# A change to a kernel

A Trainium2 kernel in Tile for eight cores. Each change is traced through the code before it is run; then its result is given, and at the end why.

## The inputs

From the reference program:

~~~python
kernel_name = 'mk_audio_tower_d1_tok_audfeat1024_r4_910d22'
~~~

The reference program's inputs, by name, type and shape, before any split over the cores:

~~~text
x: bfloat16 [32, 250, 256]
L0_tok_ln_gamma: bfloat16 [512]
L0_tok_ln_beta: bfloat16 [512]
L0_tok_W: bfloat16 [256, 512]
L0_tok_b: bfloat16 [256]
L0_attn_W_q: bfloat16 [256, 256]
L0_attn_W_k: bfloat16 [256, 256]
L0_attn_W_v: bfloat16 [256, 256]
L0_attn_b_q: bfloat16 [256]
L0_attn_b_k: bfloat16 [256]
L0_attn_b_v: bfloat16 [256]
L0_ffn_shared_up: bfloat16 [1024, 256]
L0_ffn_shared_gate: bfloat16 [1024, 256]
L0_ffn_shared_down: bfloat16 [256, 1024]
L0_ffn_routed_up: bfloat16 [7, 1024, 256]
L0_ffn_routed_gate: bfloat16 [7, 1024, 256]
L0_ffn_routed_down: bfloat16 [7, 256, 1024]
L0_ffn_router_w: bfloat16 [7, 256]
~~~

## The kernel

This version passes the check below.

~~~python
from concourse import bass, mybir
from concourse.dve_ops import TENSOR_TENSOR_REDUCE
from concourse.masks import make_identity
F32 = mybir.dt.float32
BF = mybir.dt.bfloat16
F16 = mybir.dt.float16
I32 = mybir.dt.int32
ACT = mybir.ActivationFunctionType
ALU = mybir.AluOpType
AX = mybir.AxisListType
CORES = ("core_a", "core_b", "hbm")
NB, T, D, FI, E, DFF = 4, 125, 256, 512, 7, 1024
TOK = NB * T
SL = 2 * TOK
GROUP = [list(range(8))]
GROUPS = [[7], [0, 1], [2, 3, 4], [5, 6]]
def input_shard_spec():
    return {
        "x": (CORES, None, None),
        "L0_ffn_shared_gate": (CORES, None),
        "L0_ffn_shared_up": (CORES, None),
        "L0_ffn_shared_down": (None, CORES),
        "L0_ffn_routed_gate": (None, CORES, None),
        "L0_ffn_routed_up": (None, CORES, None),
        "L0_ffn_routed_down": (None, None, CORES),
    }
def two(ap):
    return ap.rearrange("p (j t) -> p j t", j=2)
def kernel(tc, ins, outs):
    nc = tc.nc
    with (
        tc.sbuf_pool(name="const", bufs=1) as cp,
        tc.sbuf_pool(name="work", bufs=2) as wp,
        tc.psum_pool(name="psum", bufs=1) as pp,
    ):
        k = Kernel(tc, nc, ins, outs[0], cp, wp, pp)
        with tc.manual_schedule(engines={nc.tensor.engine, nc.scalar.engine, nc.vector.engine}):
            with tc.sbuf_pool(name="early", bufs=1) as ep:
                k.front(ep)
                k.gather()
            with tc.sbuf_pool(name="late", bufs=1, reuse_waits="tile") as lp:
                k.ffn(lp)
class Kernel:
    def __init__(self, tc, nc, ins, out, cp, wp, pp):
        self.tc, self.nc, self.ins, self.out = tc, nc, ins, out
        self.cp, self.wp, self.pp = cp, wp, pp
    def bank(self, shape, dt, tag="g"):
        return self.pp.tile(shape, dt, name=tag, tag=tag, bufs=4 if tag == "g" else 2)
    def front(self, ep):
        nc, ins, cp, wp, tc = self.nc, self.ins, self.cp, self.wp, self.tc
        zero = ep.tile([128, 512], BF, name="zero")
        nc.vector.memset(zero[:], 0.0)
        xt = ep.tile([T, NB, FI], BF, name="xt")
        wtok = ep.tile([128, 2, FI], BF, name="wtok")
        for b in range(NB):
            nc.sync.dma_start(out=xt[:, b, :], in_=ins["x"][b].rearrange("(t r) c -> t (r c)", r=2))
        gb = cp.tile([8, 128], BF, name="gb")
        rows = cp.tile([16, 128], BF, name="rows")
        nc.scalar.dma_start(out=wtok[:], in_=ins["L0_tok_W"].rearrange("(k p) f -> p k f", p=128))
        nc.scalar.dma_start(out=gb[0:4, :], in_=ins["L0_tok_ln_gamma"].rearrange("(c p) -> c p", p=128))
        nc.scalar.dma_start(out=gb[4:8, :], in_=ins["L0_tok_ln_beta"].rearrange("(c p) -> c p", p=128))
        nc.scalar.preload_act_table_set("natural_log_exp_and_others")
        ident = self.ident = cp.tile([128, 128], BF, name="ident")
        make_identity(nc, ident[:])
        eps = cp.tile([128, 1], F32, name="eps")
        nc.gpsimd.memset(eps[:], 1e-5)
        ones = cp.tile([1, 128], BF, name="ones")
        nc.gpsimd.memset(ones[:], 1.0)
        btok = cp.tile([1, D], BF, name="btok")
        nc.gpsimd.dma_start(out=btok[:], in_=ins["L0_tok_b"].rearrange("(o d) -> o d", o=1))
        nc.gpsimd.dma_start(out=rows[0:2, :], in_=ins["L0_attn_b_q"].rearrange("(c p) -> c p", p=128))
        nc.gpsimd.dma_start(out=rows[2:16, :], in_=ins["L0_ffn_router_w"].rearrange("e (c p) -> (e c) p", p=128))
        bv = cp.tile([T, D], BF, name="bv")
        nc.gpsimd.dma_start(out=bv[:], in_=ins["L0_attn_b_v"].rearrange("(o d) -> o d", o=1).broadcast_to([T, D]))
        wq = ep.tile([128, 2, D], BF, name="wq")
        wk = ep.tile([128, 2, D], BF, name="wk")
        wv = ep.tile([128, 2, D], BF, name="wv")
        gn = ep.tile([128, 8, D], BF, name="gn")
        un = ep.tile([128, 8, D], BF, name="un")
        dn = ep.tile([128, 2, 8, 128], BF, name="dn")
        nc.sync.dma_start(out=gn[:, 7, :], in_=ins["L0_ffn_shared_gate"][:, :])
        nc.sync.dma_start(out=un[:, 7, :], in_=ins["L0_ffn_shared_up"][:, :])
        nc.sync.dma_start(out=dn[:, :, 7, :], in_=ins["L0_ffn_shared_down"].rearrange("(k p) f -> p k f", p=128))
        nc.sync.dma_start(out=wq[:], in_=ins["L0_attn_W_q"].rearrange("(k p) f -> p k f", p=128))
        nc.sync.dma_start(out=wk[:], in_=ins["L0_attn_W_k"].rearrange("(k p) f -> p k f", p=128))
        nc.sync.dma_start(out=wv[:], in_=ins["L0_attn_W_v"].rearrange("(k p) f -> p k f", p=128))
        for a, b in ((0, 2), (2, 7)):
            nc.sync.dma_start(out=gn[:, a:b, :], in_=ins["L0_ffn_routed_gate"][a:b].rearrange("e p h -> p e h"))
            nc.sync.dma_start(out=un[:, a:b, :], in_=ins["L0_ffn_routed_up"][a:b].rearrange("e p h -> p e h"))
            for k in range(2):
                nc.sync.dma_start(out=dn[:, k, a:b, :], in_=ins["L0_ffn_routed_down"][a:b, k * 128:(k + 1) * 128, :].rearrange("e p f -> p e f"))
        mine = self.mine = [ep.tile([128, len(g), 768], BF, name=f"mine{i}") for i, g in enumerate(GROUPS)]
        full = self.full = [cp.tile([128, 8, len(g), 768], BF, name=f"full{i}") for i, g in enumerate(GROUPS)]
        self.w = {e: full[i][:, :, j, :] for i, g in enumerate(GROUPS) for j, e in enumerate(g)}
        junk = self.pp.tile([128, 512], F32, name="junk", tag="acc1")
        def warm(n):
            for _ in range(n):
                nc.tensor.matmul(junk[:], zero[:, 0:128], zero[:], start=True, stop=True)
        halves = []
        def wtrans(e):
            i, j = next((i, g.index(e)) for i, g in enumerate(GROUPS) if e in g)
            p = self.pp.tile([128, 768], BF, name="wt", tag="acc0")
            for k in range(2):
                nc.tensor.transpose(p[:, k * 128:(k + 1) * 128], gn[:, e, k * 128:(k + 1) * 128], ident[:])
            for k in range(2):
                nc.tensor.transpose(p[:, 256 + k * 128:256 + (k + 1) * 128], un[:, e, k * 128:(k + 1) * 128], ident[:])
            for k in range(2):
                nc.tensor.transpose(p[:, 512 + k * 128:512 + (k + 1) * 128], dn[:, k, e, :], ident[:])
            for h in range(2):
                halves.append(lambda h=h: nc.scalar.copy(mine[i][:, j, h * 384:(h + 1) * 384], p[:, h * 384:(h + 1) * 384]))
        def evac(n=1):
            for _ in range(n):
                halves.pop(0)()
        def stats(src, mv, j, name):
            st = wp.tile([T, 6], F32, name=name + "st")
            nc.vector.bn_stats(st[:], src)
            return lambda: nc.vector.bn_aggr(mv[:, j, :], st[:])
        def rsqrt(mv, name):
            r = wp.tile([T, 2], F32, name=name + "rs")
            nc.scalar.activation(r[:], mv[:, :, 1], ACT.Ln, bias=eps[0:T, :])
            nc.scalar.activation(r[:], r[:], ACT.Exp, scale=-0.5)
            return r
        def normalise(dst, src, mv, r, j):
            nc.vector.tensor_scalar(dst, src, mv[:, j, 0:1], r[:, j:j + 1], ALU.subtract, ALU.mult)
        h1 = self.h2 = cp.tile([T, NB, D], F32, name="h1")
        hnT = ep.tile([128, 2, TOK], BF, name="hnT")
        xn = [ep.tile([T, 2, FI], BF, name=f"xn{g}") for g in range(2)]
        hn = [x[:, :, 0:D] for x in xn]
        xnT = [ep.tile([128, 4, 2, T], BF, name=f"xnT{g}") for g in range(2)]
        mv1 = [wp.tile([T, 2, 2], F32, name=f"mv1{g}") for g in range(2)]
        mv2 = [wp.tile([T, 2, 2], F32, name=f"mv2{g}") for g in range(2)]
        mv3 = [wp.tile([T, 2, 2], F32, name=f"mv3{g}") for g in range(2)]
        wtT = ep.tile([128, 4, D], BF, name="wtT")
        wtg = ep.tile([128, 4, D], BF, name="wtg")
        colf = cp.tile([128, 4], F32, name="colf")
        colb = cp.tile([128, 4], BF, name="colb")
        brow = cp.tile([1, D], BF, name="brow")
        S = [slice(2 * g * T, (2 * g + 2) * T) for g in range(2)]
        B2 = [slice(2 * g, 2 * g + 2) for g in range(2)]
        def x_transpose(g):
            p = self.bank([128, 4, 2, T + 1], BF)
            for j in range(2):
                for c in range(4):
                    nc.tensor.transpose(p[:, c, j, 0:T], xn[g][:, j, c * 128:(c + 1) * 128], ident[0:T, 0:T])
                (nc.scalar.copy if j else nc.vector.tensor_copy)(xnT[g][:, :, j, :], p[:, :, j, 0:T])
        def project(g):
            q = self.bank([T, 2, D], F32)
            for j in range(2):
                for c in range(4):
                    nc.tensor.matmul(q[:, j, :], xnT[g][:, c, j, :], wtg[:, c, :], start=(c == 0), stop=False)
                nc.tensor.matmul(q[:, j, :], ones[:, 0:T], brow[:], start=False, stop=True)
                nc.scalar.activation(h1[:, 2 * g + j, :], q[:, j, :], ACT.Relu)
        def hn_transpose(g):
            p = self.bank([128, 2, 2, T + 1], BF)
            for c in range(2):
                for j in range(2):
                    nc.tensor.transpose(p[:, c, j, 0:T], hn[g][:, j, c * 128:(c + 1) * 128], ident[0:T, 0:T])
            nc.vector.tensor_copy(two(hnT[:, 0, S[g]]), p[:, 0, :, 0:T])
            nc.scalar.copy(two(hnT[:, 1, S[g]]), p[:, 1, :, 0:T])
        qT = ep.tile([128, 2, TOK], BF, name="qT")
        kT = ep.tile([128, 2, TOK], BF, name="kT")
        bqs = cp.tile([128, 2], BF, name="bqs")
        rwt = cp.tile([128, 14], BF, name="rwt")
        self.rw = rwt[:].rearrange("p (e c) -> p c e", c=2)
        vt = ep.tile([T, NB, D], BF, name="vt")
        pe = ep.tile([T, NB, T], BF, name="pe")
        peT = ep.tile([T, NB, T], BF, name="peT")
        nmax = cp.tile([T, NB], F32, name="nmax")
        rinv = cp.tile([T, NB], F32, name="rinv")
        onec = cp.tile([128, 1], BF, name="onec")
        nc.gpsimd.memset(onec[:], 1.0)
        hn3 = self.hn3 = cp.tile([T, NB, D], F16, name="hn3")
        hn3T = self.hn3T = cp.tile([128, 2, TOK], BF, name="hn3T")
        ident16 = self.ident16 = cp.tile([128, 128], F16, name="ident16")
        nc.gpsimd.tensor_copy(ident16[:], ident[:])
        def qk(g):
            pk = self.bank([128, 2, 2 * T], F32)
            pq = self.bank([128, 2, 2 * T], F32)
            for p, w in ((pk, wk), (pq, wq)):
                for m in range(2):
                    for k in range(2):
                        nc.tensor.matmul(p[:, m, :], w[:, k, m * 128:(m + 1) * 128], hnT[:, k, S[g]], start=(k == 0), stop=(k == 1))
            nc.scalar.copy(kT[:, :, S[g]], pk[:])
            nc.vector.tensor_scalar(qT[:, :, S[g]], pq[:], 0.0625, None, ALU.mult)
        def values(g):
            p = self.bank([T, 2, D], F32, "m")
            for j in range(2):
                b = 2 * g + j
                for k in range(2):
                    nc.tensor.matmul(p[:, j, :], hnT[:, k, b * T:(b + 1) * T], wv[:, k, :], start=(k == 0), stop=(k == 1))
            return lambda: nc.scalar.copy(vt[:, B2[g], :], p[:])
        def scores(g):
            sp = self.bank([T, 2, T], F32)
            for j in range(2):
                b = 2 * g + j
                kb = slice(b * T, (b + 1) * T)
                for k in range(2):
                    nc.tensor.matmul(sp[:, j, :], bqs[:, k:k + 1].broadcast_to([128, T]), kT[:, k, kb], start=(k == 0), stop=False)
                for k in range(2):
                    nc.tensor.matmul(sp[:, j, :], qT[:, k, kb], kT[:, k, kb], start=False, stop=(k == 1))
            nc.vector.tensor_reduce(nmax[:, B2[g]], sp[:], axis=AX.X, op=ALU.max, negate=True)
            for j in range(2):
                b = 2 * g + j
                nc.scalar.activation(pe[:, b, :], sp[:, j, :], ACT.Exp, bias=nmax[:, b:b + 1])
        def probs(g):
            p = self.bank([T, 2, T + 1], BF)
            for j in range(2):
                nc.tensor.transpose(p[:, j, 0:T], pe[:, 2 * g + j, :], ident[0:T, 0:T])
            nc.vector.tensor_copy(peT[:, B2[g], :], p[:, :, 0:T])
        def attend(g):
            z = self.bank([T, 2], F32, "m")
            p = self.bank([T, 2, D], F32)
            for j in range(2):
                nc.tensor.matmul(z[:, j:j + 1], peT[:, 2 * g + j, :], onec[0:T, :], start=True, stop=True)
            nc.vector.reciprocal(rinv[:, B2[g]], z[:])
            for j in range(2):
                b = 2 * g + j
                nc.tensor.matmul(p[:, j, :], peT[:, b, :], vt[:, b, :], start=True, stop=True)
            fs = []
            for j in range(2):
                b = 2 * g + j
                nc.vector.scalar_tensor_tensor(h1[:, b, :], p[:, j, :], rinv[:, b:b + 1], h1[:, b, :], ALU.mult, ALU.add)
            for j in range(2):
                fs.append(stats(h1[:, 2 * g + j, :], mv3[g], j, "c"))
            for f in fs:
                f()
            return rsqrt(mv3[g], "c")
        def ln3(g, r):
            for j in range(2):
                b = 2 * g + j
                normalise(hn3[:, b, :], h1[:, b, :], mv3[g], r, j)
        def hn3_transpose(g):
            p = self.bank([128, 2, 2, T + 1], F16)
            for j in range(2):
                for c in range(2):
                    nc.tensor.transpose(p[:, c, j, 0:T], hn3[:, 2 * g + j, c * 128:(c + 1) * 128], ident16[0:T, 0:T])
            nc.vector.tensor_copy(two(hn3T[:, 0, S[g]]), p[:, 0, :, 0:T])
            nc.scalar.copy(two(hn3T[:, 1, S[g]]), p[:, 1, :, 0:T])
        warm(5)
        wp2 = []
        for h in range(2):
            p = self.bank([128, 2, D], BF)
            for c in range(2):
                for k in range(2):
                    nc.tensor.transpose(p[:, c, k * 128:(k + 1) * 128], wtok[:, k, (2 * h + c) * 128:(2 * h + c + 1) * 128], ident[:])
            wp2.append(p)
        rp = self.bank([128, 8], BF, "m")
        nc.tensor.transpose(rp[:], gb[:], ident[0:8, 0:8])
        a0 = stats(xt[:, 0, :], mv1[0], 0, "a")
        a1 = stats(xt[:, 1, :], mv1[0], 1, "a")
        a0()
        a1()
        nc.scalar.copy(wtT[:, 0:2, :], wp2[0][:])
        r = rsqrt(mv1[0], "a")
        a0 = stats(xt[:, 2, :], mv1[1], 0, "a")
        nc.vector.tensor_copy(colf[:], rp[:, 0:4])
        nc.vector.tensor_copy(colb[:], rp[:, 4:8])
        a0()
        for j in range(2):
            normalise(xn[0][:, j, :], xt[:, j, :], mv1[0], r, j)
        stats(xt[:, 3, :], mv1[1], 1, "a")()
        nc.scalar.copy(wtT[:, 2:4, :], wp2[1][:])
        for c in range(2):
            nc.scalar.activation(wtg[:, c, :], wtT[:, c, :], ACT.Copy, scale=colf[:, c:c + 1])
        for c in range(2, 4):
            nc.gpsimd.tensor_scalar(wtg[:, c, :], wtT[:, c, :], colf[:, c:c + 1], None, ALU.mult)
        warm(2)
        x_transpose(0)
        bp = self.bank([1, D], F32, "m")
        nc.tensor.matmul(bp[:], ones[:, 0:1], btok[:], start=True, stop=False)
        for c in range(4):
            nc.tensor.matmul(bp[:], colb[:, c:c + 1], wtT[:, c, :], start=False, stop=(c == 3))
        r = rsqrt(mv1[1], "a")
        nc.scalar.copy(brow[:], bp[:])
        for j in range(2):
            normalise(xn[1][:, j, :], xt[:, 2 + j, :], mv1[1], r, j)
        wtrans(7)
        project(0)
        x_transpose(1)
        evac(2)
        rp = self.bank([128, 16], BF, "m")
        nc.tensor.transpose(rp[:], rows[:], ident[0:16, 0:16])
        a0 = stats(h1[:, 0, :], mv2[0], 0, "b")
        a1 = stats(h1[:, 1, :], mv2[0], 1, "b")
        a0()
        a1()
        nc.vector.tensor_scalar(bqs[:], rp[:, 0:2], 0.0625, None, ALU.mult)
        nc.vector.tensor_copy(rwt[:], rp[:, 2:16])
        project(1)
        r = rsqrt(mv2[0], "b")
        for j in range(2):
            normalise(hn[0][:, j, :], h1[:, j, :], mv2[0], r, j)
        a0 = stats(h1[:, 2, :], mv2[1], 0, "b")
        a1 = stats(h1[:, 3, :], mv2[1], 1, "b")
        wtrans(0)
        hn_transpose(0)
        a0()
        a1()
        r = rsqrt(mv2[1], "b")
        evac(2)
        for j in range(2):
            normalise(hn[1][:, j, :], h1[:, 2 + j, :], mv2[1], r, j)
        qk(0)
        v0 = values(0)
        for b in range(NB):
            nc.gpsimd.tensor_add(h1[:, b, :], h1[:, b, :], bv[:])
        hn_transpose(1)
        v0()
        scores(0)
        wtrans(1)
        qk(1)
        probs(0)
        v1 = values(1)
        evac(2)
        scores(1)
        v1()
        r = attend(0)
        wtrans(2)
        probs(1)
        ln3(0, r)
        evac(2)
        r = attend(1)
        hn3_transpose(0)
        wtrans(3)
        nc.scalar.preload_act_table_set("silu_and_others")
        ln3(1, r)
        hn3_transpose(1)
        evac(2)
        self.wtrans, self.evac = wtrans, evac
    def gather(self):
        tc, mine, full = self.tc, self.mine, self.full
        self.router()
        for e in range(4, E):
            self.wtrans(e)
            self.evac(2)
        with tc.collective(replica_groups=GROUP, shared_outs=[f[:] for f in full], sems=len(GROUPS)) as cc:
            for i in range(len(GROUPS)):
                cc.remote_dma_broadcast_einops(full[i][:], mine[i][:], remote_sem=cc.sems[i], repeat="R p e f -> S p R e f")
            for i in range(len(GROUPS)):
                cc.wait_inc(cc.sems[i], 16, acquire=[full[i][:]])
    def router(self):
        nc, cp = self.nc, self.cp
        lp = self.bank([T, NB, E], F32, "m")
        for b in range(NB):
            for k in range(2):
                nc.tensor.matmul(lp[:, b, :], self.hn3T[:, k, b * T:(b + 1) * T], self.rw[:, k, :], start=(k == 0), stop=(k == 1))
        iot = cp.tile([T, 2, NB, E], F32, name="iot")
        nc.gpsimd.iota(iot[:], pattern=[[0, 2], [0, NB], [1, E]], base=0, channel_multiplier=0, allow_small_or_imprecise_dtypes=True)
        lg = cp.tile([T, NB, 8], F32, name="lg")
        nc.gpsimd.memset(lg[:, :, E:], -3.0e38)
        nc.vector.tensor_copy(lg[:, :, 0:E], lp[:])
        mx = cp.tile([T, NB, 8], F32, name="mx")
        ix = cp.tile([T, NB, 8], mybir.dt.uint32, name="ix")
        for b in range(NB):
            nc.vector.max(mx[:, b, :], lg[:, b, :])
        for b in range(NB):
            nc.vector.max_index(ix[:, b, :], mx[:, b, :], lg[:, b, :])
        top = ix[:, :, 0:2].rearrange("p b i -> p i b").unsqueeze(3).broadcast_to([T, 2, NB, E])
        oh = self.oh = cp.tile([T, 2, NB, E], F32, name="oh")
        lt = cp.tile([T, 2, NB, E], F32, name="lt")
        mk = self.mk = cp.tile([T, NB, E], BF, name="mk")
        cm = self.cm = cp.tile([T, NB, E], BF, name="cm")
        nc.vector.tensor_tensor(oh[:], iot[:], top, ALU.is_equal)
        nc.vector.tensor_tensor(lt[:], iot[:], top, ALU.is_gt)
        nc.vector.tensor_tensor(mk[:], oh[:, 0], oh[:, 1], ALU.add)
        nc.vector.tensor_tensor(cm[:], lt[:, 0], lt[:, 1], ALU.add)
        ld = self.ld = cp.tile([T, NB, E], F32, name="ld")
        nc.vector.tensor_tensor(ld[:], lg[:, :, 0:E], mx[:, :, 0:1].broadcast_to([T, NB, E]), ALU.subtract)
        self.th = cp.tile([T, NB, E], F32, name="th")
    def slots_pe(self):
        nc = self.nc
        mk, cm = self.mk, self.cm
        sl = self.sl = self.bank([T, NB, E], F32, "m")
        nc.tensor.matmul(sl[:], self.upper[0:T, 0:T], mk[:], start=True, stop=False)
        for b in range(3):
            nc.tensor.matmul(sl[:, b + 1:, :], self.allone[0:T, 0:T], mk[:, b:b + 1, :].broadcast_to([T, 3 - b, E]), start=False, stop=False, skip_group_check=True)
        for b in range(NB):
            nc.tensor.matmul(sl[:], self.allone[0:T, 0:T], cm[:, b:b + 1, :].broadcast_to([T, NB, E]), start=False, stop=(b == 3))
        cn = self.cn = self.bank([T, 2, E], F32, "m")
        for i, src in enumerate((mk, cm)):
            for b in range(NB):
                nc.tensor.matmul(cn[:, i, :], self.allone[0:T, 0:T], src[:, b, :], start=(b == 0), stop=(b == 3))
    def ffn(self, lp):
        tc, nc, cp, wp, pp = self.tc, self.nc, self.cp, self.wp, self.pp
        allone = self.allone = cp.tile([128, 128], BF, name="allone")
        nc.gpsimd.memset(allone[:], 1.0)
        upper = self.upper = cp.tile([128, 128], BF, name="upper")
        nc.gpsimd.affine_select(upper[:], allone[:], pattern=[[1, 128]], compare_op=ALU.is_gt, fill=0.0, base=0, channel_multiplier=-1)
        slots16 = cp.tile([T, SL], F16, name="slots16")
        nc.gpsimd.iota(slots16[:], pattern=[[1, SL]], base=0, channel_multiplier=0, allow_small_or_imprecise_dtypes=True)
        slotid = cp.tile([T, 8], F32, name="slotid")
        nc.gpsimd.iota(slotid[:], pattern=[[T, 8]], base=0, channel_multiplier=1, allow_small_or_imprecise_dtypes=True)
        xg = cp.tile([128, 2, SL + TOK], BF, name="xg")
        nc.gpsimd.memset(xg[:, :, SL:], 0.0)
        yt = [cp.tile([128, 2, TOK], BF, name=f"yt{i}") for i in range(2)]
        for t in yt:
            nc.gpsimd.memset(t[:], 0.0)
        acc = [pp.tile([T, 2, D], F32, name=f"acc{g}", tag=f"acc{g}") for g in range(2)]
        P = cp.tile([T, NB, SL], F16, name="P")
        sb = cp.tile([T, 2, TOK], F16, name="sb")
        s12 = cp.tile([T, 2, NB], F32, name="s12")
        s16 = cp.tile([T, 2, NB], F16, name="s16")
        cnt = cp.tile([1, 2, 8], I32, name="cnt")
        rng = cp.tile([T, 2, E], F32, name="rng")
        hbufs = [cp.tile([128, 8, TOK], BF, name="hs0"), lp.tile([128, 8, TOK], BF, name="hs1")]
        def slots_dve():
            nc.vector.memset(cnt[:], 1)
            tmp = cp.tile([T, 2, NB, E], F32, name="tmp")
            nc.vector.tensor_tensor(tmp[:], self.oh[:], self.sl[:].unsqueeze(1).broadcast_to([T, 2, NB, E]), ALU.mult)
            nc.vector.reduce_sum(s12[:], tmp[:], axis=AX.X)
            nc.vector.tensor_copy(s16[:], s12[:])
            nc.vector.tensor_scalar(cnt[:, 0, 0:E], self.cn[0:1, 0, :], 1.0, None, ALU.max)
            nc.vector.tensor_copy(cnt[:, 1, 0:E], self.cn[0:1, 1, :])
            nc.vector.tensor_copy(rng[:, 0, :], self.cn[:, 1, :])
            nc.vector.tensor_tensor(rng[:, 1, :], self.cn[:, 0, :], rng[:, 0, :], ALU.add)
        pq = [wp.tile([T, TOK], F16, name=f"pq{i}", bufs=1) for i in range(2)]
        def build_p(h, b):
            c = slice(h * TOK, (h + 1) * TOK)
            q = pq[b % 2]
            nc.vector.tensor_scalar(q[:], slots16[:, c], s12[:, 0, b:b + 1], None, ALU.is_equal)
            nc.vector.tensor_scalar(P[:, b, c], slots16[:, c], s12[:, 1, b:b + 1], None, ALU.is_equal)
            if b % 2:
                for x in (b - 1, b):
                    nc.vector.tensor_tensor(P[:, x, c], P[:, x, c], pq[x % 2][:], ALU.add)
        def bcast_slots():
            for i in range(2):
                p = self.bank([T, NB, T], F32, "m")
                for b in range(NB):
                    nc.tensor.matmul(p[:, b, :], s16[:, i, b:b + 1].broadcast_to([T, T]), self.ident16[0:T, 0:T], start=True, stop=True)
                nc.scalar.copy(sb[:, i, :], p[:].rearrange("p b t -> p (b t)"))
        def dispatch(h):
            for d in range(2):
                p = self.bank([128, TOK], F32, "m")
                for b in range(NB):
                    nc.tensor.matmul(p[:], self.hn3[:, b, d * 128:(d + 1) * 128], P[:, b, h * TOK:(h + 1) * TOK], start=(b == 0), stop=(b == 3))
                nc.scalar.copy(xg[:, d, h * TOK:(h + 1) * TOK], p[:])
        w = self.w[7]
        hs = hbufs[0]
        def sgate(r):
            g = self.bank([128, TOK], F32)
            u = self.bank([128, TOK], F32)
            for k in range(2):
                nc.tensor.matmul(g[:], w[:, r, k * 128:(k + 1) * 128], self.hn3T[:, k, :], start=(k == 0), stop=(k == 1))
            for k in range(2):
                nc.tensor.matmul(u[:], w[:, r, 256 + k * 128:256 + (k + 1) * 128], self.hn3T[:, k, :], start=(k == 0), stop=(k == 1))
            s = wp.tile([128, TOK], BF, name="s")
            v = wp.tile([128, TOK], BF, name="v")
            nc.scalar.activation(s[:], g[:], ACT.Silu)
            nc.scalar.copy(v[:], u[:])
            nc.vector.tensor_tensor(hs[:, r, :], s[:], v[:], ALU.mult)
        def sdown(r):
            for b in range(NB):
                nc.tensor.matmul(acc[b // 2][:, b % 2, :], hs[:, r, b * T:(b + 1) * T], w[:, r, 512:768],
                                 start=(r == 0 and b % 2 == 0), stop=False, skip_group_check=True)
        why = "counts and offsets of a 500-token top-2 dispatch, clamped to at least 1 when written"
        def load_regs(eng, row, lo, hi):
            return nc.values_load_multi_w_load_instructions(
                cnt[0:1, row, :], engines=[eng.engine], min_val=lo, max_val=hi, skip_runtime_bounds_check_because=why)[1]
        def widths(eng):
            ns = load_regs(eng, 0, 1, TOK)
            for i in range(0, 8, 4):
                eng.move_shape([eng.shape_register(e) for e in range(i, i + 4)], [[(1, ns[e]), (1, 1), (1, 1), (1, 1)] for e in range(i, i + 4)])
        pieces = [(h, b) for h in range(2) for b in range(NB)]
        for r in range(10):
            if r < 8:
                sgate(r)
            if r == 0:
                nc.scalar.activation(self.th[:], self.ld[:], ACT.Tanh, scale=0.5)
            if r == 1:
                self.slots_pe()
                slots_dve()
            if r >= 1 and pieces:
                build_p(*pieces.pop(0))
            if r == 3:
                bcast_slots()
            if r == 4:
                widths(nc.tensor)
            if r == 5:
                widths(nc.scalar)
            if r == 6:
                dispatch(0)
            if r >= 2:
                sdown(r - 2)
        widths(nc.vector)
        offv = load_regs(nc.vector, 1, 0, SL)
        def dyn(eng, e, ap):
            return ap.shape_from_register(eng.shape_register(e))
        def slot_weights():
            ex = cp.tile([T, NB, E], F32, name="ex")
            den = cp.tile([T, NB, E], F32, name="den")
            nc.vector.tensor_scalar(den[:], self.th[:], -1.0, 1.0, ALU.mult, ALU.add)
            nc.vector.reciprocal(den[:], den[:])
            nc.vector.scalar_tensor_tensor(ex[:], self.th[:], 1.0, den[:], ALU.add, ALU.mult)
            zs = cp.tile([T, NB], F32, name="zs")
            ts = cp.tile([T, NB], F32, name="ts")
            nc.vector.reduce_sum(zs[:], ex[:], axis=AX.X)
            nc.vector.tensor_tensor(ex[:], ex[:], self.mk[:], ALU.mult)
            nc.vector.reduce_sum(ts[:], ex[:], axis=AX.X)
            nc.vector.scalar_tensor_tensor(ts[:], zs[:], 1e-9, ts[:], ALU.mult, ALU.add)
            nc.vector.reciprocal(ts[:], ts[:])
            W = cp.tile([T, NB, E], F16, name="W")
            nc.vector.tensor_tensor(W[:], ex[:], ts[:].unsqueeze(2).broadcast_to([T, NB, E]), ALU.mult)
            em = cp.tile([T, 8, E], F32, name="em")
            em2 = cp.tile([T, 8, E], F32, name="em2")
            sid = slotid[:].unsqueeze(2).broadcast_to([T, 8, E])
            nc.vector.tensor_tensor(em[:], sid, rng[:, 0:1, :].broadcast_to([T, 8, E]), ALU.is_ge)
            nc.vector.tensor_tensor(em2[:], sid, rng[:, 1:2, :].broadcast_to([T, 8, E]), ALU.is_lt)
            nc.vector.tensor_tensor(em[:], em[:], em2[:], ALU.mult)
            p = self.bank([T, 8, E], F32)
            for s in range(8):
                for b in range(NB):
                    nc.tensor.matmul(p[:, s, :], P[:, b, s * T:(s + 1) * T], W[:, b, :], start=(b == 0), stop=(b == 3))
            ws = cp.tile([T, 8], F32, name="ws")
            nc.vector.tensor_tensor(em[:], p[:], em[:], ALU.mult)
            nc.vector.reduce_sum(ws[:], em[:], axis=AX.X)
            return ws
        ya = lp.tile([128, 2, SL + TOK], BF, name="ya")
        ys = lp.tile([T, 8, D], BF, name="ys")
        cs = lp.tile([T, 8, TOK], BF, name="cs")
        cs_ops = []
        for s in range(8):
            q = lp.tile([T, TOK], BF, name="cq", bufs=2)
            cs_ops.append(lambda s=s, q=q: nc.vector.tensor_scalar(q[:], sb[:, 0, :], slotid[:, s:s + 1], None, ALU.is_equal))
            cs_ops.append(lambda s=s: nc.vector.tensor_scalar(cs[:, s, :], sb[:, 1, :], slotid[:, s:s + 1], None, ALU.is_equal))
            cs_ops.append(lambda s=s, q=q: nc.vector.tensor_tensor(cs[:, s, :], cs[:, s, :], q[:], ALU.add))
        xes, hss, ms = {}, {}, {}
        def fetch(e):
            xes[e] = wp.tile([128, 2, TOK], BF, name="xe")
            nc.vector.tensor_copy(xes[e][:], xg[:, :, 0:TOK] if e == 0 else xg[:, :, bass.ds(offv[e], TOK)])
        def rgate(e, r):
            pe = lambda ap: dyn(nc.tensor, e, ap)
            w, x = self.w[e], xes[e]
            if r == 0:
                hss[e] = hbufs[(e + 1) % 2]
            g = self.bank([128, TOK], F32)
            u = self.bank([128, TOK], F32)
            for k in range(2):
                nc.tensor.matmul(pe(g[:]), w[:, r, k * 128:(k + 1) * 128], pe(x[:, k, :]), start=(k == 0), stop=(k == 1))
            for k in range(2):
                nc.tensor.matmul(pe(u[:]), w[:, r, 256 + k * 128:256 + (k + 1) * 128], pe(x[:, k, :]), start=(k == 0), stop=(k == 1))
            s = wp.tile([128, TOK], BF, name="s")
            nc.scalar.activation(dyn(nc.scalar, e, s[:]), dyn(nc.scalar, e, g[:]), ACT.Silu)
            dv = lambda ap: dyn(nc.vector, e, ap)
            nc.vector.custom_op(TENSOR_TENSOR_REDUCE, out=dv(hss[e][:, r, :]), in0=dv(u[:]), in1=dv(s[:]), s0=0.0, s1=1.0)
        def rdown(e, r):
            pe = lambda ap: dyn(nc.tensor, e, ap)
            w = self.w[e]
            if r == 0:
                ms[e] = [self.bank([128, TOK], F32, "m") for c in range(2)]
            for c in range(2):
                nc.tensor.matmul(pe(ms[e][c][:]), w[:, r, 512 + c * 128:512 + (c + 1) * 128], pe(hss[e][:, r, :]), start=(r == 0), stop=(r == 7))
            if r == 7:
                y = yt[e % 2]
                for c in range(2):
                    nc.scalar.activation(dyn(nc.scalar, e, y[:, c, :]), dyn(nc.scalar, e, ms[e][c][:]), ACT.Copy)
                nc.vector.tensor_copy(ya[:, :, bass.ds(offv[e], TOK)], y[:])
        fetch(0)
        dispatch(1)
        pending = []
        for e in range(E):
            for r in range(8):
                rgate(e, r)
                if (e, r) == (0, 2):
                    fetch(1)
                if r == 2 and 1 <= e < E - 1:
                    fetch(e + 1)
                if (e, r) == (2, 0):
                    ws = slot_weights()
                if cs_ops and r % 2 and e >= 1:
                    cs_ops.pop(0)()
                pending.append((e, r))
                while len(pending) > (3 if pending[0][1] == 0 else 2):
                    rdown(*pending.pop(0))
        for x in pending:
            rdown(*x)
        for op in cs_ops:
            op()
        for s in range(8):
            p = self.bank([T, D], BF)
            for c in range(2):
                nc.tensor.transpose(p[:, c * 128:(c + 1) * 128], ya[:, c, s * T:(s + 1) * T], self.ident[:])
            if s % 2:
                nc.vector.tensor_scalar(ys[:, s, :], p[:], ws[:, s:s + 1], None, ALU.mult)
            else:
                nc.scalar.activation(ys[:, s, :], p[:], ACT.Copy, scale=ws[:, s:s + 1])
        fin = [lp.tile([T, 2, D], BF, name=f"fin{g}") for g in range(2)]
        allf = [lp.tile([T, 8, 2, D], BF, name=f"allf{g}") for g in range(2)]
        for g in range(2):
            for s in range(8):
                for j in range(2):
                    b = 2 * g + j
                    nc.tensor.matmul(acc[g][:, j, :], cs[:, s, b * T:(b + 1) * T], ys[:, s, :], start=False, stop=(s == 7), skip_group_check=True)
            nc.vector.tensor_tensor(fin[g][:], acc[g][:], self.h2[:, 2 * g:2 * g + 2, :], ALU.add)
        with tc.collective(replica_groups=GROUP, shared_outs=[a[:] for a in allf], sems=2) as cc:
            for g in range(2):
                cc.remote_dma_broadcast_einops(allf[g][:], fin[g][:], remote_sem=cc.sems[g], repeat="R p b f -> S p R b f")
            for g in range(2):
                cc.wait_inc(cc.sems[g], 16, acquire=[allf[g][:]])
        o = self.out.rearrange("(r g b) t d -> g t r b d", r=8, g=2)
        for g in range(2):
            for r in range(8):
                (nc.sync if r % 2 else nc.scalar).dma_start(out=o[g][:, r], in_=allf[g][:, r])
~~~

## The check

Each version is built for the chip and then run in the instruction-level simulator with its race detector on. The run must end, and the outputs must be finite and agree with the reference within bounds. A version can fail by a data race, a semaphore race, a deadlock, NaN or inf, wrong values, a read of memory that it has not written, or a refusal by the build. The simulator fills memory that was never written with NaN and refuses most reads of bytes that still belong to an earlier tile. Tile gives a tile its slot at its first write; tiles of one tag take their slots in the order in which the code first writes them, while other ready work may be reordered; a deadlock over slots is found when the kernel is built.

## Change 1, to the kernel above

~~~diff
--- before.py
+++ after.py
@@ -34,10 +34,9 @@
         tc.psum_pool(name="psum", bufs=1) as pp,
     ):
         k = Kernel(tc, nc, ins, outs[0], cp, wp, pp)
-        with tc.manual_schedule(engines={nc.tensor.engine, nc.scalar.engine, nc.vector.engine}):
+        with tc.manual_schedule(engines={nc.tensor.engine, nc.scalar.engine, nc.vector.engine, nc.gpsimd.engine}):
             with tc.sbuf_pool(name="early", bufs=1) as ep:
                 k.front(ep)
-                k.gather()
             with tc.sbuf_pool(name="late", bufs=1, reuse_waits="tile") as lp:
                 k.ffn(lp)
 class Kernel:
@@ -56,9 +55,9 @@
             nc.sync.dma_start(out=xt[:, b, :], in_=ins["x"][b].rearrange("(t r) c -> t (r c)", r=2))
         gb = cp.tile([8, 128], BF, name="gb")
         rows = cp.tile([16, 128], BF, name="rows")
-        nc.scalar.dma_start(out=wtok[:], in_=ins["L0_tok_W"].rearrange("(k p) f -> p k f", p=128))
         nc.scalar.dma_start(out=gb[0:4, :], in_=ins["L0_tok_ln_gamma"].rearrange("(c p) -> c p", p=128))
         nc.scalar.dma_start(out=gb[4:8, :], in_=ins["L0_tok_ln_beta"].rearrange("(c p) -> c p", p=128))
+        nc.scalar.dma_start(out=wtok[:], in_=ins["L0_tok_W"].rearrange("(k p) f -> p k f", p=128))
         nc.scalar.preload_act_table_set("natural_log_exp_and_others")
         ident = self.ident = cp.tile([128, 128], BF, name="ident")
         make_identity(nc, ident[:])
@@ -92,14 +91,17 @@
         mine = self.mine = [ep.tile([128, len(g), 768], BF, name=f"mine{i}") for i, g in enumerate(GROUPS)]
         full = self.full = [cp.tile([128, 8, len(g), 768], BF, name=f"full{i}") for i, g in enumerate(GROUPS)]
         self.w = {e: full[i][:, :, j, :] for i, g in enumerate(GROUPS) for j, e in enumerate(g)}
-        junk = self.pp.tile([128, 512], F32, name="junk", tag="acc1")
+        self.nw = 0
         def warm(n):
+            junk = self.pp.tile([128, 512], F32, name="junk", tag=f"acc{self.nw % 2}")
+            self.nw += 1
             for _ in range(n):
                 nc.tensor.matmul(junk[:], zero[:, 0:128], zero[:], start=True, stop=True)
         halves = []
         def wtrans(e):
             i, j = next((i, g.index(e)) for i, g in enumerate(GROUPS) if e in g)
-            p = self.pp.tile([128, 768], BF, name="wt", tag="acc0")
+            p = self.pp.tile([128, 768], BF, name="wt", tag=f"acc{self.nw % 2}")
+            self.nw += 1
             for k in range(2):
                 nc.tensor.transpose(p[:, k * 128:(k + 1) * 128], gn[:, e, k * 128:(k + 1) * 128], ident[:])
             for k in range(2):
@@ -236,36 +238,36 @@
                     nc.tensor.transpose(p[:, c, j, 0:T], hn3[:, 2 * g + j, c * 128:(c + 1) * 128], ident16[0:T, 0:T])
             nc.vector.tensor_copy(two(hn3T[:, 0, S[g]]), p[:, 0, :, 0:T])
             nc.scalar.copy(two(hn3T[:, 1, S[g]]), p[:, 1, :, 0:T])
-        warm(5)
-        wp2 = []
+        gather = tc.collective(replica_groups=GROUP, shared_outs=[f[:] for f in full], sems=len(GROUPS))
+        cc = gather.__enter__()
+        def send(i):
+            cc.remote_dma_broadcast_einops(full[i][:], mine[i][:], remote_sem=cc.sems[i], repeat="R p e f -> S p R e f")
+        warm(6)
+        rp = self.bank([128, 8], BF, "m")
+        nc.tensor.transpose(rp[:], gb[:], ident[0:8, 0:8])
+        warm(2)
+        a0 = stats(xt[:, 0, :], mv1[0], 0, "a")
+        a1 = stats(xt[:, 1, :], mv1[0], 1, "a")
+        a0()
+        nc.vector.tensor_copy(colf[:], rp[:, 0:4])
+        a1()
+        r = rsqrt(mv1[0], "a")
+        a0 = stats(xt[:, 2, :], mv1[1], 0, "a")
+        nc.vector.tensor_copy(colb[:], rp[:, 4:8])
+        a0()
+        for j in range(2):
+            normalise(xn[0][:, j, :], xt[:, j, :], mv1[0], r, j)
         for h in range(2):
             p = self.bank([128, 2, D], BF)
             for c in range(2):
                 for k in range(2):
                     nc.tensor.transpose(p[:, c, k * 128:(k + 1) * 128], wtok[:, k, (2 * h + c) * 128:(2 * h + c + 1) * 128], ident[:])
-            wp2.append(p)
-        rp = self.bank([128, 8], BF, "m")
-        nc.tensor.transpose(rp[:], gb[:], ident[0:8, 0:8])
-        a0 = stats(xt[:, 0, :], mv1[0], 0, "a")
-        a1 = stats(xt[:, 1, :], mv1[0], 1, "a")
-        a0()
+            nc.scalar.copy(wtT[:, 2 * h:2 * h + 2, :], p[:])
+        a1 = stats(xt[:, 3, :], mv1[1], 1, "a")
         a1()
-        nc.scalar.copy(wtT[:, 0:2, :], wp2[0][:])
-        r = rsqrt(mv1[0], "a")
-        a0 = stats(xt[:, 2, :], mv1[1], 0, "a")
-        nc.vector.tensor_copy(colf[:], rp[:, 0:4])
-        nc.vector.tensor_copy(colb[:], rp[:, 4:8])
-        a0()
-        for j in range(2):
-            normalise(xn[0][:, j, :], xt[:, j, :], mv1[0], r, j)
-        stats(xt[:, 3, :], mv1[1], 1, "a")()
-        nc.scalar.copy(wtT[:, 2:4, :], wp2[1][:])
-        for c in range(2):
-            nc.scalar.activation(wtg[:, c, :], wtT[:, c, :], ACT.Copy, scale=colf[:, c:c + 1])
-        for c in range(2, 4):
-            nc.gpsimd.tensor_scalar(wtg[:, c, :], wtT[:, c, :], colf[:, c:c + 1], None, ALU.mult)
-        warm(2)
         x_transpose(0)
+        for c in range(4):
+            (nc.vector if c % 2 else nc.gpsimd).tensor_scalar(wtg[:, c, :], wtT[:, c, :], colf[:, c:c + 1], None, ALU.mult)
         bp = self.bank([1, D], F32, "m")
         nc.tensor.matmul(bp[:], ones[:, 0:1], btok[:], start=True, stop=False)
         for c in range(4):
@@ -276,28 +278,32 @@
             normalise(xn[1][:, j, :], xt[:, 2 + j, :], mv1[1], r, j)
         wtrans(7)
         project(0)
+        evac(1)
         x_transpose(1)
-        evac(2)
+        evac(1)
+        send(0)
         rp = self.bank([128, 16], BF, "m")
         nc.tensor.transpose(rp[:], rows[:], ident[0:16, 0:16])
         a0 = stats(h1[:, 0, :], mv2[0], 0, "b")
         a1 = stats(h1[:, 1, :], mv2[0], 1, "b")
         a0()
         a1()
-        nc.vector.tensor_scalar(bqs[:], rp[:, 0:2], 0.0625, None, ALU.mult)
-        nc.vector.tensor_copy(rwt[:], rp[:, 2:16])
+        wtrans(0)
         project(1)
         r = rsqrt(mv2[0], "b")
         for j in range(2):
             normalise(hn[0][:, j, :], h1[:, j, :], mv2[0], r, j)
         a0 = stats(h1[:, 2, :], mv2[1], 0, "b")
         a1 = stats(h1[:, 3, :], mv2[1], 1, "b")
-        wtrans(0)
+        warm(2)
         hn_transpose(0)
+        evac(1)
         a0()
         a1()
         r = rsqrt(mv2[1], "b")
-        evac(2)
+        nc.vector.tensor_scalar(bqs[:], rp[:, 0:2], 0.0625, None, ALU.mult)
+        nc.vector.tensor_copy(rwt[:], rp[:, 2:16])
+        evac(1)
         for j in range(2):
             normalise(hn[1][:, j, :], h1[:, 2 + j, :], mv2[1], r, j)
         qk(0)
@@ -305,39 +311,40 @@
         for b in range(NB):
             nc.gpsimd.tensor_add(h1[:, b, :], h1[:, b, :], bv[:])
         hn_transpose(1)
+        wtrans(1)
         v0()
         scores(0)
-        wtrans(1)
+        evac(2)
+        send(1)
         qk(1)
         probs(0)
         v1 = values(1)
-        evac(2)
+        wtrans(2)
         scores(1)
         v1()
         r = attend(0)
-        wtrans(2)
+        evac(1)
+        wtrans(3)
         probs(1)
+        evac(1)
         ln3(0, r)
+        wtrans(4)
         evac(2)
         r = attend(1)
+        wtrans(5)
         hn3_transpose(0)
-        wtrans(3)
+        wtrans(6)
+        evac(2)
         nc.scalar.preload_act_table_set("silu_and_others")
         ln3(1, r)
         hn3_transpose(1)
-        evac(2)
-        self.wtrans, self.evac = wtrans, evac
-    def gather(self):
-        tc, mine, full = self.tc, self.mine, self.full
         self.router()
-        for e in range(4, E):
-            self.wtrans(e)
-            self.evac(2)
-        with tc.collective(replica_groups=GROUP, shared_outs=[f[:] for f in full], sems=len(GROUPS)) as cc:
-            for i in range(len(GROUPS)):
-                cc.remote_dma_broadcast_einops(full[i][:], mine[i][:], remote_sem=cc.sems[i], repeat="R p e f -> S p R e f")
-            for i in range(len(GROUPS)):
-                cc.wait_inc(cc.sems[i], 16, acquire=[full[i][:]])
+        evac(4)
+        send(2)
+        send(3)
+        for i in range(len(GROUPS)):
+            cc.wait_inc(cc.sems[i], 16, acquire=[full[i][:]])
+        gather.__exit__(None, None, None)
     def router(self):
         nc, cp = self.nc, self.cp
         lp = self.bank([T, NB, E], F32, "m")
~~~

### Trace

1. The diff, hunk by hunk.
 - `manual_schedule` gains `nc.gpsimd.engine`, and `k.gather()` goes.
 - The `wtok` load moves behind the two `gb` loads.
 - `warm` and `wtrans` take tag `acc{nw % 2}`, with `nw` raised by each call. Pool `bufs=1` gives one bank per tag.
 - The collective is opened by `__enter__` before the warm-up, with a helper `send(i)`. The opening order changes: `rp` first, then stats, then `wtok` transposes into tag "g". `wtg` is computed on GpSimd (c=0,2) and VectorE (c=1,3).
 - `evac`, `send`, `warm(2)` and `wtrans` are spread out, and the `bqs`/`rwt` reads move later.
 - The router, the last evacuations, sends 2 and 3, the four `wait_inc` calls and `__exit__` now end `front`.

2. Names. `self.wtrans` and `self.evac` were used only in the removed `gather`. `self.router()` reads `self.hn3T` and `self.rw`, both set earlier in `front`. `mine`, `full` and `GROUP` exist before `gather = tc.collective(...)`. `ffn` reads `self.w`, which is still set.

3. The `acc` tags by hand. `warm(6)` nw=0 acc0; `warm(2)` nw=1 acc1; `wtrans(7)` nw=2 acc0; `wtrans(0)` nw=3 acc1; `warm(2)` nw=4 acc0; `wtrans(1)` nw=5 acc1; `wtrans(2)` acc0; `wtrans(3)` acc1; `wtrans(4)` acc0; `wtrans(5)` acc1; `wtrans(6)` nw=10 acc0. PSUM use is 4 + 2 + 1 + 1 = 8 banks, the full count. A `wt` tile is 1536 bytes and `junk` 2048, so each fits one bank.

4. Is each predecessor evacuated? `wtrans(7)` adds 7a and 7b, and both `evac(1)` calls pop them before `warm(2)` takes acc0. 0a and 0b are popped before `wtrans(1)` takes acc1. 1a and 1b are popped by `evac(2)` before `wtrans(3)`. 2a is popped before `wtrans(3)` and 2b before `wtrans(4)` takes acc0. 3a and 3b are popped after `wtrans(4)` and before `wtrans(5)`. At `wtrans(6)` the list holds 4a, 4b, 5a, 5b, yet acc0 still belongs to expert 4.

5. Does that last one deadlock? The code order is `wtrans(5)`, `hn3_transpose(0)`, `wtrans(6)`, `evac(2)`. TensorE stops at the first transpose of expert 6 until 4a and 4b have read. The ScalarE queue before 4a holds 3a, 3b, the `rsqrt` of `attend(1)` and the copy of `hn3_transpose(0)`. Their TensorE producers are all ahead of `wtrans(6)`. The VectorE and GpSimd operations that they need (`reciprocal`, `scalar_tensor_tensor`, the `bv` adds) are also earlier. 4a and 4b need only `wtrans(4)`. The wait graph has no cycle as long as order is held per engine, which is what the `engines=` set names. A release depends on the tile's accessors, and other ready work may go ahead of the blocked write. If the builder kept one total order over the listed engines, this would be a slot deadlock; no printed line shows such an order.

6. The rest of the list. `evac(2)` takes 4a and 4b, and after the router `evac(4)` takes 5a, 5b, 6a, 6b. Total halves: 16 added and 16 popped (2 for expert 7, 2 each for 0 to 6), and in the order of step 4 `halves.pop(0)` never meets an empty list. The final `acc` tiles of `ffn` are first written in `sdown(0)`, after all of these.

7. What each send reads. `GROUPS` is [7], [0,1], [2,3,4], [5,6]. `send(0)` follows 7b. `send(1)` follows 1b, with 0a and 0b earlier. `send(2)` and `send(3)` follow 6b. Every byte of `mine[i]` is therefore written before its send in code order, and the tracked accesses carry the wait.

8. Does the early collective hang across cores? Each core issues all four sends before its first `wait_inc`. A send needs only local evacuations and the peers' readiness. If the ready signals come at `__enter__`, they stand before any blocking receive on every core. The four semaphores are separate and each waits for 16, as before. `full` lives in the const pool, has a single owner and is read only in `ffn`, after `acquire=[full[i][:]]`. The implementation of `__enter__` and `__exit__` is not printed.

9. GpSimd now in program order. Its queue holds setup, DMA issues, `onec`, `ident16`, `wtg` c=0 and c=2, the `bv` adds, then the router `iota` and `memset`, then the `ffn` setup. If sends or waits also sit there, a `send(1)` between the adds and the router waits only for ScalarE copies. Those need the earlier `bv` adds at most. Waiting there delays `allone` and `upper`, but no peer's send of this gather depends on them.

10. Operands of `wtg`. `wtT`, `colf` and `wtg` are all SBUF, so the GpSimd form has no PSUM operand. The Trainium skill's PSUM page bars GpSimd from PSUM altogether. The VectorE form has one tensor input and a [128,1] fp32 scalar. `colf` is written right after `a0()`, and `wtT[:, 0:4]` is covered by h=0 (0:2) and h=1 (2:4).

11. "m" tiles, two slots: `rp`, `bp`, second `rp`, `values(0)`, `values(1)`. The first `rp` is last read by the `colb` copy, ahead of the second `rp`. The second is last read by `rwt`, ahead of `qk(0)` and of `values(1)`, which reuses its slot. `bqs` is written before `scores(0)`, and `rwt` before the router.

12. "g" tiles, four slots: `wtok` h0, h1, `x_transpose(0)`, `project(0)`, then `x_transpose(1)` on the first. Its reader `nc.scalar.copy(wtT...)` is earlier. The later sequence `project(1)`, `hn_transpose(0)`, `qk(0)` takes slots whose readers have all been written in the code before.

13. Work tiles. `ast` has two slots: `a0` and `a1` are both aggregated before the third `bn_stats`, and the fourth reuses the second's. `bst` and `cst` behave alike. `r` is consumed by `normalise` or `ln3` before each rebinding: `ln3(0, r)` precedes `r = attend(1)`.

14. Accumulation and banks. Junk matmuls use `start=True` on the whole bank and nothing reads them. Transposes do not accumulate. ScalarE reading one half of `wt` cannot overlap the next writer of that bank, since that is a new tile waiting for release.

15. Late pool. `mine` is in `early`, and `late` reuses those bytes with `reuse_waits="tile"`. The sends are tracked readers of `mine`, so the wait remains. Table sets: both Ln and Exp of `attend(1)` precede the silu preload, and the copies after it are filler functions present in every set.

16. Weighing. No value, race or unwritten read was found. The riskiest new access is the write of expert 6 into acc0 before 4a and 4b in code order. It is closed by `evac(2)` right after it on the independent ScalarE queue. The second risk is compute inside the open collective, which no printed line forbids. The forecast is that the version passes, with a slot deadlock as the main alternative.

Verdict before the run: it passes the check (chance of passing: 72 in 100).

### Result

The version passed the check.

## Why change 1 passed

A near version deadlocked:

~~~text
concourse.bass_interp.DeadlockException: Deadlock detected!
Tile junk_538 (needed by I-539, InstMatmult from kernel.py::99) is waiting for a slot of tag 'acc1' of pool 'psum' (bufs=1); all of that tag's slots are held by wt_514.
If the tiles on a line above must be live at the same time, raise bufs= for their tag or give some of them another tag.
Core 0, ins I-540, InstMatmult from kernel.py::99 deadlocked waiting for instruction I-539, InstMatmult from kernel.py::99 to start in instruction I-540
Core 0, ins I-544, InstMatmult from kernel.py::238 deadlocked waiting for instruction I-540, InstMatmult from kernel.py::99 to start in instruction I-544
[cut]
~~~

From that version to this one:

~~~diff
--- before.py
+++ after.py
@@ -337,5 +337,4 @@
         evac(2)
         nc.scalar.preload_act_table_set("silu_and_others")
-        warm(2)
         ln3(1, r)
         hn3_transpose(1)
~~~

The easiest place to break is the alternation of the one-slot tags `acc0` and `acc1`. `wtrans(6)` takes `acc0` while expert 4's tile still has both halves unread. The `evac(2)` that directly follows reads them. Everything ahead of those copies on ScalarE, such as the copy in `hn3_transpose(0)`, needs only TensorE work written before `wtrans(6)`. The slot therefore comes free.

The near version had `warm(2)` after that `evac(2)`. By the `nw` count this is call 11, so `junk` asks for `acc1`, which expert 5's tile holds. The message says the same: `junk_538` waits for `acc1`, held by `wt_514`, which by the same count is expert 5's tile. Expert 5's halves are popped only by `evac(4)`, after `hn3_transpose(1)` and the router. ScalarE must first do the copy in `hn3_transpose(1)`, whose TensorE transposes stand behind the junk matmuls. The message shows this link: I-544 waits for I-540, and I-540 for I-539. That closes the cycle.

Without `warm(2)`, no write to an `acc` tag stands between `wtrans(6)` and `evac(4)`. The deciding rule is shown by the code and message: with one slot and manual order, the holder's last read must not depend on work queued behind the new tile's first write.

On a chip. No chip run of this version is shown, and a pass in the simulator leaves that open.

The trace in hindsight. Step 5 decided it, on the counts of steps 3, 4 and 6. The recount agrees: `wtrans(6)` is call 10 and takes `acc0`, 4a to 5b are then pending, and 16 halves are added and 16 popped. Step 5 guessed that order is held per engine; the pass settles that this one blocked slot is harmless. Step 8 left the collective's blocking open: `wait_inc` itself holds no engine by default, and here the four calls stand behind all the compute inside the open collective, so that compute is not stalled by them. Step 11's list leaves out the `z` tiles of `attend` and the router's `lp`, though the pass shows no fault there.

To carry over. When one-slot PSUM tags alternate by a call counter under a manual schedule, recount the tag of every later call and check that the previous holder's last read does not depend on anything queued behind the new tile's first write on its engine.
